# Warped input, low-rank expert feed-forward, attention pooling and language adapter

A Trainium2 kernel in raw Bass, and a series of changes to it. Each change is traced through the code, then its result is given.

The kernel handles the batch as NP pairs of images and runs a software pipeline in which the engine bodies shown compute, for index i, the warp of pair i + 1, the feed-forward of pair i and the attention tail of pair i - 1. A setup phase transposes the weights on the tensor engine, adds low-rank products in PSUM, and has the scalar engine write each result to SBUF, while the vector engine adds a low part for the jobs whose kind is not in `plain`. In the loop the tensor engine accumulates the up, low-rank and down products in named PSUM banks, the scalar engine evacuates and applies functions, and the vector engine forms low parts, warp products and residuals, while the sync engine loads expert weights, offsets and images. Counting semaphores order the engines, with waits computed from the pair index. The vector engine also orders its own dependent instructions through `dve_chain`, which `body` clears on entry and counts in `count`.

## The inputs

The reference program's inputs, by name, type and shape:

~~~text
x: float32 [64, 128, 512]
fside_Bx2_0: float32 [64, 2]
condB_angle: float32 [64]
itok_B_0_7: int32 [64]
itok_B_0_2: int32 [64]
itok_B_0_8: int32 [64]
L1_cond_wi: float32 [2048, 512]
L1_cond_wo: float32 [512, 2048]
L1_cond_common_wi_a: float32 [16, 512]
L1_cond_common_wi_b: float32 [2048, 16]
L1_cond_common_wo_a: float32 [16, 2048]
L1_cond_common_wo_b: float32 [512, 16]
L1_cond_experts_wi_a: float32 [8, 16, 512]
L1_cond_experts_wi_b: float32 [8, 2048, 16]
L1_cond_experts_wo_a: float32 [8, 16, 2048]
L1_cond_experts_wo_b: float32 [8, 512, 16]
L2_cond_W1: float32 [512, 128]
L2_cond_b1: float32 [128]
L2_cond_v: float32 [128]
L3_cond_W1: float32 [10, 512, 128]
L3_cond_b1: float32 [10, 128]
L3_cond_W2: float32 [10, 128, 512]
L3_cond_b2: float32 [10, 512]
L3_cond_gamma: float32 [10, 512]
L3_cond_beta: float32 [10, 512]
~~~

## The kernel

This version passes the check below. Parts that the changes do not touch are left out, as marked.

~~~python
import numpy as np
import concourse.bass as bass
from concourse import mybir
from contextlib import ExitStack
T = 128
D = 512
F = 2048
KT = D // 128
FT = F // 128
E, R = 8, 16
NL = 10
A = 128
ALPHA = 2.0
EPS = 1e-5
BIG = 1e30
ACT_UP = 16.0
W_UP = 64.0
PS_DOWN = 1.0 / (ACT_UP * W_UP)
RING = 8
LAG = 6
PARTS = ((0, 0), (0, 1), (1, 0))
RY = (T - 1) / D
RX = (D - 1) / T
GP = 8
NG = 8
Q = GP * GP
HALF = Q // 2
LOADED = 32
TAPS = 3
SW, SS = 76, 32
LEFT = 2 * SS
NS = (D + LEFT) // SS + 1
PADY = 5
ROWS = 144
SLOT = NS * ROWS * SW
SLOTS = 4
RUN = 4 * SW + 44
OFF_MAX = 2 * SW + 39
NT = 3 * NG
XLO, XHI = -float(LEFT), float(D)
YLO, YHI = -float(PADY), float(T)
ALU = mybir.AluOpType
ACT = mybir.ActivationFunctionType
fp32, i32, f16, bf16 = mybir.dt.float32, mybir.dt.int32, mybir.dt.float16, mybir.dt.bfloat16
def build(nc, x, fside, angle, tok_expert, tok_prompt, tok_lang, wi, wo, cwi_a, cwi_b, cwo_a, cwo_b,
          ewi_a, ewi_b, ewo_a, ewo_b, aW1, ab1, av, lW1, lb1, lW2, lb2, lgamma, lbeta, out):
    B = x.shape[0]
    NP = B // 2
    ctx = ExitStack()
    with ctx:
        def sb(name, shape, dt=fp32):
            return ctx.enter_context(nc.sbuf_tensor(name, shape, dt))
        def sem(name):
            return ctx.enter_context(nc.semaphore(name))
        def ap(handle, offset, dims):
            return bass.AP(handle.tensor, offset, dims)
        strips = nc.dram_tensor("strips", (SLOTS, NS, ROWS, SW), fp32).ap()
        ia_dram = nc.dram_tensor("ia_dram", (E, 128, KT * 4 * R), f16).ap()
        ib_dram = nc.dram_tensor("ib_dram", (E, 2, 2, R, F), f16).ap()
        oa_dram = nc.dram_tensor("oa_dram", (E, 128, FT * 2 * R), f16).ap()
        ob_dram = nc.dram_tensor("ob_dram", (E, 4, R, 2 * D), f16).ap()
        frac_dram = nc.dram_tensor("frac_dram", (B, 2 * Q), fp32).ap()
        offs_dram = nc.dram_tensor("offs_dram", (B, Q), i32).ap()
        mask_dram = nc.dram_tensor("mask_dram", (3, T, T), fp32).ap()
        group_dram = nc.dram_tensor("group_dram", (128, B, NT), fp32).ap()
        wiT = sb("wiT", [128, 2, KT, F], f16)
        woT = sb("woT", [128, 2, FT, D], f16)
        N_IA, N_OA = KT * 4 * R, FT * 2 * R
        experts = sb("experts", [128, E * (N_IA + N_OA) + 2 * F + 2 * D], f16)
        cuts_all = np.cumsum([0, E * N_IA, 2 * F, E * N_OA, 2 * D]).tolist()
        ia_all, ib_all, oa_all, ob_all = (experts[:, a:b] for a, b in zip(cuts_all[:-1], cuts_all[1:]))
        cuts_now = np.cumsum([0, 2 * N_IA, F, 2 * N_OA, 2 * D]).tolist()
        ia_now, ib_now, oa_now, ob_now = (experts[:, a:b] for a, b in zip(cuts_now[:-1], cuts_now[1:]))
        ewiaT = ia_now.rearrange("p (k t s c) -> p k t s c", k=2, t=KT, s=2)
        ewibT = ib_now
        ewoaT = oa_now.rearrange("p (k t c) -> p k t c", k=2, t=FT)
        ewobT = ob_now.rearrange("p (s d) -> p s d", s=2)
        aw1 = sb("aw1", [128, KT, A])
        ab1c = sb("ab1c", [A, 1])
        avc = sb("avc", [A, 1])
        vneg = sb("vneg", [A, T])
        lb2_parts = sb("lb2_parts", [96, D], bf16)
        ident = sb("ident", [128, 128])
        prompt_mask = sb("prompt_mask", [T, 3, T])
        is_prefix = sb("is_prefix", [128, B])
# ... lines 86 to 92 left out
        N_WIN, N_PROD, N_TAPS = 2 * NG * RUN, TAPS * TAPS * D // 2, 2 * TAPS * D
# ... lines 94 to 105 left out
        group_all = work[:, 0:B * NT].rearrange("p (b c) -> p b c", c=NT)
        frac_all = group_all[:, :, 0:2 * NG].rearrange("p b (x g) -> p b x g", x=2)
        gather_all = group_all[:, :, 2 * NG:NT].bitcast(i32)
        xs = sb("xs", [T, 2, 2, D])
        x1T = sb("x1T", [128, 2, KT, 2 * T], f16)
        hidden = sb("hidden", [128, 4, 2 * T])
        hidden_parts = sb("hidden_parts", [128, 2, RING, 2 * T], f16)
        low_i = sb("low_i", [128, 2 * T], f16)
        low_o = sb("low_o", [128, 2 * T], f16)
        x2 = sb("x2", [T, 2, 2, D])
        xT = sb("xT", [128, 2, KT, T])
        att = sb("att", [A, 2, T])
        masked = sb("masked", [T, 2, T])
        probs = sb("probs", [T, 2, T])
        probsT = sb("probsT", [T, 2, T])
        hA = att
        neg_max = sb("neg_max", [T, 2])
        row_sum = sb("row_sum", [T, 2])
        pool_scale = sb("pool_scale", [T, 2])
# ... lines 125 to 138 left out
        NA = B + 1
# ... lines 140 to 146 left out
        group = warp_sum[:, 2 * Q + 2 * NG:2 * Q + 4 * NG].rearrange("p (a g) -> p a g", a=2)
        shift = masked[:, 0, :].rearrange("p (b c) -> p b c", c=2)[:, 0:B, :]
        ids_i, ids = (t[:, :, :].rearrange("p k t -> p (k t)")[:, 0:2 * B].rearrange("p (n b) -> p n b", n=2)
                      for t in (probs, probsT))
        ids_i = ids_i.bitcast(i32)
        banks = [ctx.enter_context(nc.psum_tensor(f"bank{n}", [128, 512], fp32)) for n in range(8)]
        up_ps = [banks[0], banks[1]]
        down_ps = [banks[2], banks[3]]
        low_ps = banks[4]
        tr_ps = banks[5]
        mid_ps = banks[6]
        wide_ps = banks[7]
        in_loaded = sem("in_loaded")
        wi_in = [sem("wi_in0"), sem("wi_in1")]
        wo_in = [sem("wo_in0"), sem("wo_in1")]
        common_in = sem("common_in")
        corr_in = sem("corr_in")
        ewib_in = sem("ewib_in")
        zero_ready = sem("zero_ready")
# ... lines 166 to 194 left out
        low_i_ps = sem("low_i_ps")
        low_i_hi = sem("low_i_hi")
        low_i_ready = sem("low_i_ready")
        up_done = sem("up_done")
        hidden_hi = sem("hidden_hi")
        hidden_ready = sem("hidden_ready")
        down_done = sem("down_done")
        low_o_ps = sem("low_o_ps")
        low_o_hi = sem("low_o_hi")
        low_o_ready = sem("low_o_ready")
        ffn_done = sem("ffn_done")
        x2_ready = sem("x2_ready")
        x2T_ps = sem("x2T_ps")
        xT_ready = sem("xT_ready")
        att_ps = sem("att_ps")
        att_ready = sem("att_ready")
        score_ps = sem("score_ps")
        masked_ready = sem("masked_ready")
        probs_ready = sem("probs_ready")
# ... lines 214 to 232 left out
        expert_ob_in = sem("expert_ob_in")
        def ge(eng, s, n):
            if not isinstance(n, int) or n > 0:
                eng.wait_ge(s, n)
        def there(i, first):
            return not isinstance(i, int) or first <= i < NP + first
        room = woT[:, :, :, :].rearrange("p s t d -> p (s t d)").bitcast(fp32)
# ... lines 240 to 258 left out
        def load_wi(eng, r):
            eng.dma_start(st_wi[r % 2].rearrange("p (t d) -> p t d", t=4),
                          wi[r * 512:(r + 1) * 512, :].rearrange("(t p) d -> p t d", p=128)).then_inc(wi_in[r % 2], 16)
        def load_wo(eng, r):
            eng.dma_start(st_wo[r % 2], wo[r * 128:(r + 1) * 128, :]).then_inc(wo_in[r % 2], 16)
        jobs = ([("cwib", t) for t in range(FT // 4)] + [("cwob", 0)] + [("wi", t) for t in range(FT)]
                + [("ewia", 0), ("lb1", 0)] + [("ewoa", t) for t in range(4)] + [("ewob", 0)]
# ... lines 266 to 295 left out
        CORR = 2 + KT + 4
# ... lines 297 to 348 left out
            def load_pix(a, k, par):
                s = 2 * par + k
                ge(sp, win_used, a * 2 + (k - 3))
                sp.dma_start(frac_pix[:, s, :], frac_dram[bass.ds(a * 2 + k, 1), :].broadcast_to([128, 2 * Q])).then_inc(pix_in[s], 16)
                sp.dma_start(offs[:, s, :], offs_dram[bass.ds(a * 2 + k, 1), :]).then_inc(pix_in[s], 16)
                sp.dma_start(group_now[:, s, :], group_dram[:, bass.ds(a * 2 + k, 1), :].squeeze(1)).then_inc(pix_in[s], 16)
            def load_x(a, k, q):
                if isinstance(a, int) and a < 2:
                    ge(sp, x1_ready, a * 2 + (k - 1))
                else:
                    sp.wait_ge(x2_ready, a * 2 + (k - 3))
                sp.dma_start(xs[:, q, k, :], x[bass.ds(a * 2 + k, 1)].squeeze(0)).then_inc(x_in[k], 16)
# ... lines 361 to 372 left out
            def pick_expert(n):
                return bass.ds(sp.value_load(expert_row[0:1, bass.ds(n, 1)], min_val=0, max_val=E - 1), 1)
            def load_expert_in(a):
                ge(sp, up_done, a * FT)
                for k in range(2):
                    pick = pick_expert(a * 2 + k)
                    sp.dma_start(ewiaT[:, k].rearrange("p t s c -> p (t s c)"), ia_dram[pick].squeeze(0)).then_inc(expert_i_in, 16)
                    sp.dma_start(ewibT[k * 64:(k + 1) * 64, :], ib_dram[pick].squeeze(0).rearrange("c s r f -> (c s r) f")).then_inc(expert_i_in, 16)
            def load_expert_oa(a):
                picks = [pick_expert(a * 2 + k) for k in range(2)]
                ge(sp, down_done, a * FT)
                for k, pick in enumerate(picks):
                    sp.dma_start(ewoaT[:, k].rearrange("p t c -> p (t c)"), oa_dram[pick].squeeze(0)).then_inc(expert_oa_in, 16)
            def load_expert_ob(a):
                picks = [pick_expert(a * 2 + k) for k in range(2)]
                ge(sp, x2_ready, a * 2)
                for k, pick in enumerate(picks):
                    sp.dma_start(ob_now[k * 64:(k + 1) * 64, :], ob_dram[pick].squeeze(0).rearrange("c r d -> (c r) d")).then_inc(expert_ob_in, 16)
            def load_lang(c, k):
                lang = sp.value_load(lang_row[0:1, bass.ds(c * 2 + k, 1)], min_val=0, max_val=NL - 1)
                pick = bass.ds(lang, 1)
                sp.dma_start(lw1[:, k, :, :], lW1[pick].squeeze(0).rearrange("(t p) a -> p t a", p=128)).then_inc(lang_in[k], 16)
                sp.dma_start(lw2[:, k, :], lW2[pick].squeeze(0)).then_inc(lang_in[k], 16)
                sp.dma_start(gamma_b[:, k, :], lgamma[pick, :].broadcast_to([T, D])).then_inc(lang_in[k], 16)
            def load_mask(c, k):
                prompt = sp.value_load(prompt_row[0:1, bass.ds(c * 2 + k, 1)], min_val=0, max_val=2)
                ge(sp, probs_ready, c * 2 + (k - 1))
                sp.dma_start(masked[:, k, :], mask_dram[bass.ds(prompt, 1)].squeeze(0)).then_inc(mask_in[k], 16)
            def store(c, k):
                sp.wait_ge(y_ready, c * 2 + (k + 1))
                sp.dma_start(out[bass.ds(c * 2 + k, 1)].squeeze(0), y[:, k, :]).then_inc(stored[k], 16)
# ... lines 404 to 417 left out
            def body(i, q):
                if there(i, 0):
                    load_expert_oa(i)
                for k in range(2):
                    if there(i, -1):
                        load_x(i + 1, k, 1 - q)
                if there(i, 0):
                    load_expert_ob(i)
                for k in range(2):
                    if there(i, 1):
                        load_mask(i - 1, k)
                for k in range(2):
                    if there(i, 2):
                        store(i - 2, k)
                for k in range(2):
                    if there(i, 1):
                        load_lang(i - 1, k)
                for k in range(2):
                    if there(i, -3):
                        load_strips(i + 3, k, 1 - q)
                        if isinstance(i, int) and i == -1 and k == 1:
                            publish_experts()
                            load_expert_in(0)
                        load_pix(i + 3, k, 1 - q)
                if there(i, -1) and not (isinstance(i, int) and i == -1):
                    load_expert_in(i + 1)
# ... lines 444 to 455 left out
        def _(pool):
# ... lines 457 to 495 left out
                def link(ins):
                    count[0] += 1
                    ins.then_inc(pool_chain, 1)
                    pool.wait_ge(pool_chain, count[0])
# ... lines 500 to 508 left out
            def add_beta(c, q):
                picks = [bass.ds(pool.value_load(lang_row[0:1, bass.ds(c * 2 + k, 1)], min_val=0, max_val=NL - 1), 1)
                         for k in range(2)]
                for k, pick in enumerate(picks):
                    pool.wait_ge(adapt_read, c * 2 + (k + 1))
                    g.dma_start(x2[:, q, k, :], lbeta[pick, :].broadcast_to([T, D]), accum_op=ALU.add).then_inc(beta_in[k], 16)
            def body(i, q):
                if there(i, 2):
                    add_beta(i - 2, q)
                    deviations(i - 2)
                for k in range(2):
                    if there(i, -2):
                        gather(i + 2, k, q)
# ... lines 522 to 531 left out
        def _(dve):
            v = nc.vector
            chain = [0]
            def link(ins):
                chain[0] += 1
                ins.then_inc(set_chain, 1)
                dve.wait_ge(set_chain, chain[0])
            low_jobs = [(n, *job) for n, job in enumerate(jobs) if job[0] not in plain]
            def evacuate_low(count):
                for n, kind, t in low_jobs[:count]:
                    (high, low), src, factor = job_ends(kind, t)
                    dve.wait_ge(ev_act, n + 1)
                    if kind == "ewia":
                        pieces = [(low[c][:, m], src[:, m], high[c][:, m]) for c in range(2) for m in range(KT)]
                    elif kind == "ewoa":
                        pieces = [(low[:, m], src[:, m], high[:, m]) for m in range(4)]
                    else:
                        pieces = [(low, src, high)]
                    for low, src, high in pieces:
                        last = v.scalar_tensor_tensor(low, src, factor, high, ALU.mult, ALU.subtract)
                    last.then_inc(ev_dve, 1)
                del low_jobs[:count]
# ... lines 554 to 556 left out
            PI = 3.1415925
# ... lines 558 to 598 left out
            def floor(value, whole_i, whole, over):
                evacuate_low(1)
                link(v.tensor_copy(whole_i, value))
                link(v.tensor_copy(whole, whole_i))
                link(v.tensor_tensor(over, whole, value, ALU.is_gt))
                link(v.tensor_tensor(whole, whole, over, ALU.subtract))
            xs_flat = xs[:, 1, :, :].rearrange("p k d -> p (k d)")
            x1T_flat = x1T[:, :, :, :].rearrange("p s k t -> p (s k t)").bitcast(fp32)
            M = B * NG
# ... lines 608 to 674 left out
            def add_fractions(a, k, h, par):
                m = slice(h * D // 2, (h + 1) * D // 2)
                if h == 0:
                    dve.wait_ge(pix_in[2 * par + k], (a - par) * 24 + 48)
                for ax in range(2):
                    fg = group_now[:, 2 * par + k, ax * NG:(ax + 1) * NG]
                    fp = frac_pix[:, 2 * par + k, ax * Q + h * HALF:ax * Q + (h + 1) * HALF].rearrange("p (j i) -> p j i", i=GP)
                    v.tensor_tensor(tap_rows[:, ax, 0, m].rearrange("p (j g i) -> p j g i", g=NG, i=GP),
                                    fg.unsqueeze(1).unsqueeze(3).broadcast_to([128, GP // 2, NG, GP]),
                                    fp.unsqueeze(2).broadcast_to([128, GP // 2, NG, GP]),
                                    ALU.add).then_inc(tap_sums, 1)
            for h in range(2):
                add_fractions(0, 0, h, 0)
            def body(i, q):
                c, w = i - 1, i + 1
                ffn, tail, warp = there(i, 0), there(i, 1), there(i, -1)
                count = [0]
                def link(ins):
                    count[0] += 1
                    ins.then_inc(dve_chain, 1)
                    dve.wait_ge(dve_chain, count[0])
                def take_offsets(k, w=w, par=1 - q):
                    dve.wait_ge(pix_in[2 * par + k], (w - par) * 24 + 48)
                    count[0] += 1
                    v.tensor_copy(offs_now[:, :], offs[:, 2 * par + k, :]).then_inc(dve_chain, 1)
                def load_offsets(h, part):
                    n = LOADED // 2
                    first = h * HALF + part * n
                    v.load(regs[part * n:(part + 1) * n], offs_now[0:1, first:first + n])
                def products(k, h, start, end, w=w):
                    n = w * 2 + k
                    if h == 0 and start == 0:
                        dve.wait_ge(gathered[k], w * (16 * NG) + 16 * NG)
                    for m in range(start, end):
                        j, row = m // GP, m % GP
                        if m == 0:
                            dve.wait_ge(taps_ready, n * 2 + (h + 1))
                        at = v.snap(regs[m], min_val=0, max_val=OFF_MAX)
                        first = win[:, k, :, bass.ds(at, 1)]
                        seen = bass.AP(first.tensor, first.offset, [first.ap[0], [RUN, NG], [SW, TAPS], [1, TAPS]])
                        wx = tap[:, 1, :, h * (GP // 2) + j, :, row].rearrange("p t g -> p g t")
                        last = v.tensor_tensor(prods[:, :, :, j, :, row].rearrange("p a b g -> p g b a"), seen,
                                               wx.unsqueeze(2).broadcast_to([128, NG, TAPS, TAPS]), ALU.mult)
                    if end == HALF and h == 1:
                        last.then_inc(win_used, 1)
                        dve.wait_ge(win_used, n + 1)
                    elif end == HALF:
                        link(last)
                def sums(k, h, then=None):
                    half = slice(h * D // 2, (h + 1) * D // 2)
                    total = by_column_tap[:, 0]
                    link(v.tensor_tensor(total, total, by_column_tap[:, 1], ALU.add))
                    link(v.tensor_tensor(total, total, by_column_tap[:, 2], ALU.add))
                    v.tensor_tensor(total, total, tap_rows[:, 0, :, half], ALU.mult).then_inc(taps_used, 1)
                    if then is not None:
                        load_offsets(then, 0)
                    dve.wait_ge(taps_used, w * 4 + (k * 2 + h + 1))
                    if k == 0:
                        add_fractions(w, 1, h, 1 - q)
                    elif there(i, -2):
                        add_fractions(w + 1, 0, h, q)
                    count[0] += 1
                    v.tensor_tensor(warp_sum[:, half], total[:, 0], total[:, 1], ALU.add).then_inc(dve_chain, 1)
                    if then is not None:
                        load_offsets(then, 1)
                    dve.wait_ge(dve_chain, count[0])
                    link(v.tensor_tensor(warp_sum[:, half], warp_sum[:, half], total[:, 2], ALU.add))
                def add_warp(k):
# ... lines 743 to 747 left out
                    dve.wait_ge(x1_ready, w * 2 + (k + 1))
                def residual(k):
                    dve.wait_ge(ffn_done, c * 2 + (k + 1))
                    v.scalar_tensor_tensor(x2[:, 1 - q, k, :], down_ps[k][:, :], PS_DOWN, xs[:, 1 - q, k, :],
                                           ALU.mult, ALU.add).then_inc(x2_ready, 1)
                def low_part(out, ps, high_ready, ready):
                    for k in range(2):
                        cols = slice(k * T, (k + 1) * T)
                        high, low = (out[k * 64 + n * 32:k * 64 + (n + 1) * 32, cols] for n in range(2))
                        dve.wait_ge(high_ready, i * 2 + (k + 1))
                        v.scalar_tensor_tensor(low, ps[k * 64:k * 64 + 32, cols], ALPHA / W_UP, high,
                                               ALU.mult, ALU.subtract).then_inc(ready, 1)
                def hidden_low(g):
                    if not ffn:
                        evacuate_low(4 if g < 7 else len(jobs))
                    else:
                        f = 2 * g
                        dve.wait_ge(hidden_hi, i * FT + (f + 2))
                        v.tensor_tensor(hidden_parts[:, 1, f % RING:f % RING + 2, :], hidden[:, f % 4:f % 4 + 2, :],
                                        hidden_parts[:, 0, f % RING:f % RING + 2, :], ALU.subtract).then_inc(hidden_ready, 1)
                def x1T_low(k):
                    dve.wait_ge(x1T_hi, w * 2 + (k + 1))
                    cols = slice(k * T, (k + 1) * T)
                    v.scalar_tensor_tensor(x1T[:, 1, :, cols], up_ps[k][:, :].rearrange("p (t c) -> p t c", t=KT), ACT_UP,
                                           x1T[:, 0, :, cols], ALU.mult, ALU.subtract).then_inc(x1T_ready, 1)
                def mask_scores(k):
                    n = c * 2 + k
                    now = masked[:, k, :]
                    dve.wait_ge(mask_in[k], c * 16 + 16)
                    dve.wait_ge(score_ps, n + 1)
                    link(v.memset(neg_max[:, k:k + 1], 0.0))
                    v.tensor_tensor_reduce(out=now, in0=mid_ps[:, 0:T], in1=now, scale=1.0, scalar=3e38,
                                           op0=ALU.add, op1=ALU.min, accum_out=neg_max[:, k:k + 1]).then_inc(masked_ready, 1)
                def add_pooled(k):
# ... lines 782 to 787 left out
                    dve.wait_ge(pooled_ps, n + 1)
                    v.scalar_tensor_tensor(x3, wide_ps[:, :], ps, x3, ALU.mult, ALU.add).then_inc(x3_ready, 1)
                def adapted(k):
                    n = c * 2 + k
# ... lines 792 to 794 left out
                    v.tensor_tensor(yk, wide_ps[:, :], x2[:, 1 - q, k, :], ALU.add).then_inc(adapt_read, 1)
                def statistics(b, k):
                    yk = y[:, k, :]
                    dve.wait_ge(adapt_read, b * 2 + (k + 1))
                    link(v.bn_stats(stats[:, k, :], yk))
                    link(v.bn_aggr(mv[:, k, :], stats[:, k, :]))
                    dve.wait_ge(lang_in[k], b * 48 + 48)
                    link(v.scalar_tensor_tensor(yk, yk, mv[:, k, 0:1], gamma_b[:, k, :], ALU.subtract, ALU.mult))
                def finish(b):
                    dve.wait_ge(scale_ready, b + 1)
                    for k in range(2):
                        dve.wait_ge(beta_in[k], b * 16 + 16)
                        v.scalar_tensor_tensor(y[:, k, :], y[:, k, :], rstd[:, k:k + 1], x2[:, q, k, :],
                                               ALU.mult, ALU.add).then_inc(y_ready, 1)
                def guess_deviations():
                    link(v.tensor_scalar(var_eps[:, :], mv[:, :, 1], EPS, None, ALU.add))
                    link(v.tensor_scalar(guess_i[:, :], var_eps[:, :].bitcast(i32), 1, None, ALU.arith_shift_right))
                    v.tensor_scalar(rstd[:, :].bitcast(i32), guess_i[:, :], -1.0, float(0x5F3759DF), ALU.mult, ALU.add).then_inc(guess_ready, 1)
                dve.sem_clear(dve_chain)
                ahead = there(i, -2)
                if isinstance(i, int) and i == -1:
                    take_offsets(0)
                    dve.wait_ge(dve_chain, count[0])
                    for part in range(2):
                        load_offsets(0, part)
                    products(0, 0, 0, 16)
                if warp:
                    products(0, 0, 16, 24)
                if ffn:
                    low_part(low_i, mid_ps, low_i_hi, low_i_ready)
                if there(i, 2):
                    statistics(i - 2, 1)
                if tail:
                    for k in range(2):
                        residual(k)
                if there(i, 2):
                    guess_deviations()
                if warp:
                    products(0, 0, 24, HALF)
                hidden_low(0)
                if warp:
                    sums(0, 0, 1)
                hidden_low(1)
                if tail:
                    mask_scores(0)
                if there(i, 2):
                    finish(i - 2)
                if tail:
                    mask_scores(1)
                if warp:
                    products(0, 1, 0, 8)
                hidden_low(2)
                if warp:
                    products(0, 1, 8, HALF)
                    take_offsets(1)
                    sums(0, 1, 0)
                hidden_low(3)
                if tail:
# ... lines 853 to 877 left out
                if warp:
                    x1T_low(0)
                if tail:
                    adapted(1)
                if warp:
                    x1T_low(1)
                if tail:
                    statistics(c, 0)
                if ahead:
                    products(0, 0, 0, 16, w + 1)
                if ffn:
                    low_part(low_o, low_ps, low_o_hi, low_o_ready)
            for i in range(-1, 4):
                body(i, i % 2)
            with dve.Fori(2, NP // 2 - 1) as i:
                for q in range(2):
                    body(i * 2 + q, q)
            for i in range(NP - 2, NP + 2):
                body(i, i % 2)
        @block.scalar
        def _(act):
            s = nc.scalar
            act.wait_ge(set_ready, 2)
            s.activation(sincos[:, :, :], trig[:, :, :], ACT.Sin).then_inc(sin_ready, 1)
            tap_rows = taps.rearrange("p (x t m) -> p x t m", x=2, t=TAPS)
            def hat(a, k, h):
                n = a * 2 + k
                before, mid, after = (tap_rows[:, :, t, h * D // 2:(h + 1) * D // 2] for t in range(TAPS))
                act.wait_ge(tap_sums, n * 4 + (h * 2 + 2))
                s.activation(mid, before, ACT.Abs).then_inc(hat_mid, 1)
                s.activation(after, before, ACT.Relu)
                act.wait_ge(hat_mid, n * 2 + (h + 1))
                s.activation(mid, mid, ACT.Identity, scale=-1.0, bias=one[:, 0:1])
                s.activation(before, before, ACT.Relu, scale=-1.0).then_inc(taps_ready, 1)
            hats_after = {15: [(0, 0, 0), (0, 0, 1)], 27: [(0, 1, 0)], 35: [(0, 1, 1)], splits[-1]: [(1, 0, 0)]}
            for n, job in enumerate(jobs):
                dst, src, factor = job_ends(*job)
                act.wait_ge(pe_set, n + 1)
                for high in dst[0] if job[0] == "ewia" else [dst[0]]:
                    last = s.activation(high, src, ACT.Copy, scale=factor)
# ... lines 918 to 923 left out
                elif job == ("wi", 8):
                    act.wait_ge(strips_zero, 16 * -(-per // 2048))
                    load_wo(act, 0)
                elif job == ("wi", 15):
                    load_wo(act, 1)
                elif job in (("wo", (0, 3)), ("wo", (1, 3))):
                    load_wo(act, 2 + job[1][0])
            act.wait_ge(corr_in, 16 * CORR)
            def body(i, q):
                c, w = i - 1, i + 1
                ffn, tail, warp = there(i, 0), there(i, 1), there(i, -1)
                def copy_T(k, filled):
                    act.wait_ge(filled, c * 2 + (k + 1))
                    s.activation(xT[:, k, :, :].rearrange("p t c -> p (t c)"), tr_ps[:, :], ACT.Copy).then_inc(xT_ready, 1)
                def attend(k):
                    act.wait_ge(att_ps, c * 2 + (k + 1))
                    s.activation(att[:, k, :], mid_ps[:, 0:T], ACT.Tanh, bias=ab1c[:, 0:1]).then_inc(att_ready, 1)
                def exponentials(k):
                    act.wait_ge(masked_ready, c * 2 + (k + 1))
                    s.activation(probs[:, k, :], masked[:, k, :], ACT.Exp, bias=neg_max[:, k:k + 1], scale=-1.0,
                                 accum_out=row_sum[:, k:k + 1]).then_inc(probs_ready, 1)
                def copy_probs(k):
                    act.wait_ge(probsT_ps, c * 2 + (k + 1))
                    s.activation(probsT[:, k, :], mid_ps[:, 0:T], ACT.Copy).then_inc(probsT_ready, 1)
                def adapter_relu(k):
                    act.wait_ge(h_ps, c * 2 + (k + 1))
                    s.activation(hA[:, k, :], mid_ps[:, 0:T], ACT.Relu, bias=lb1_now[:, k:k + 1]).then_inc(h_ready, 1)
                steps = {2: [(copy_T, 0, x2T_ps)], 3: [(copy_T, 1, x2T_ps), (attend, 0)], 4: [(attend, 1)],
                         6: [(exponentials, 0)], 7: [(exponentials, 1)], 8: [(copy_probs, 0)], 9: [(copy_probs, 1)],
                         11: [(copy_T, 0, x3T_ps)], 12: [(copy_T, 1, x3T_ps)],
                         13: [(adapter_relu, 0)], 14: [(adapter_relu, 1)]}
                act.sem_clear(act_chain)
                ge(act, h_ready, c * 2)
                ge(act, adapt_ps, c * 2)
                if tail:
                    s.activation(lb1_now[:, :], lb1_img[:, bass.ds(c * 2, 2)], ACT.Copy).then_inc(act_chain, 1)
                    s.activation(lang_now[:, :, :], lang_hot[0:96, bass.ds(c * 2, 2)].unsqueeze(2).broadcast_to([96, 2, T]),
                                 ACT.Copy).then_inc(lang_ready, 1)
                    act.wait_ge(act_chain, 1)
                def project(out, ps, filled, ready):
                    act.wait_ge(filled, i + 1)
                    for k in range(2):
                        rows, cols = slice(k * 64, k * 64 + 32), slice(k * T, (k + 1) * T)
                        s.activation(out[rows, cols], ps[rows, cols], ACT.Copy, scale=ALPHA / W_UP).then_inc(ready, 1)
                if ffn:
                    project(low_i, mid_ps, low_i_ps, low_i_hi)
                hats = {}
                if warp and not (isinstance(i, int) and i == -1):
                    hats = {5: (i + 1, 0, 1), 8: (i + 1, 1, 0), 11: (i + 1, 1, 1)}
                    if there(i, -2):
                        hats[15] = (i + 2, 0, 0)
                for f in range(FT):
                    if ffn:
                        act.wait_ge(up_done, i * FT + (f + 1))
                        ge(act, hidden_ready, i * (FT // 2) + (f // 2 - 1))
                        s.activation(hidden[:, f % 4, :], up_ps[f % 2][:, 0:2 * T], ACT.Relu, scale=1.0 / W_UP)
# ... lines 980 to 984 left out
                            step[0](*step[1:])
                    if f in hats:
                        hat(*hats[f])
                if warp:
                    for k in range(2):
                        act.wait_ge(x1T_ps, w * 2 + (k + 1))
                        s.activation(x1T[:, 0, :, k * T:(k + 1) * T], up_ps[k][:, :].rearrange("p (t c) -> p t c", t=KT),
                                     ACT.Copy, scale=ACT_UP).then_inc(x1T_hi, 1)
                if ffn:
                    project(low_o, low_ps, low_o_ps, low_o_hi)
            for i in range(-1, 4):
                body(i, i % 2)
            with act.Fori(1, NP // 4 - 1) as i:
                for n in range(4):
                    body(i * 4 + n, n % 2)
            for i in range(NP - 4, NP + 2):
                body(i, i % 2)
        @block.tensor
        def _(pe):
            t = nc.tensor
            def transposes(dst, src, width=128):
                for n in range(4):
                    last = t.transpose(dst[:, n * 128:(n + 1) * 128], src(n), ident[:, :])
                return last
            def tile(n):
                return slice(n * 128, (n + 1) * 128)
            def images(k):
                return slice(k * T, (k + 1) * T)
            pe.wait_ge(consts_ready, 12)
            pe.wait_ge(common_in, 16 * 7)
            for n, (kind, j) in enumerate(jobs):
# ... lines 1016 to 1022 left out
                    st = st_cwib if kind == "cwib" else st_cwob
                    last = transposes(b[0:R, :], lambda m: st[:, 4 * j + m, :])
                elif kind == "wi":
                    if j % 4 == 0:
                        pe.wait_ge(wi_in[j // 4 % 2], 16 * (j // 8 + 1))
                    if j == 0:
                        pe.wait_ge(ev_act, 5)
                    for m in range(KT):
                        at = (j % 4) * D + m * 128
                        t.matmul(b[:, tile(m)], st_wi[j // 4 % 2][:, at:at + 128], ident[:, :], start=True, stop=False)
                        last = t.matmul(b[:, tile(m)], st_cwia[:, tile(m)], cwibT[j // 4][:, tile(j % 4)], start=False, stop=True)
                elif kind == "ewia":
                    pe.wait_ge(corr_in, 16 * CORR)
                    last = transposes(b, lambda m: st_ewia[:, tile(m)])
                elif kind == "lb1":
                    pe.wait_ge(set_ready, 3)
                    last = t.matmul(b[:, 0:B], st_lb1, lang_hot[0:NL, :], start=True, stop=True)
                elif kind == "ewoa":
                    last = transposes(b, lambda m: st_ewoa[:, tile(4 * j + m)])
                elif kind == "ewob":
                    last = transposes(b, lambda m: st_ewob[:, m].rearrange("p e r -> p (e r)"))
                elif kind == "ewib":
                    if j == 0:
                        pe.wait_ge(ewib_in, 16 * FT)
                    last = transposes(b, lambda m: st_ewib[:, 4 * j + m].rearrange("p e r -> p (e r)"))
                else:
                    dt, j = j
                    if j == 0:
                        pe.wait_ge(wo_in[dt % 2], 16 * (dt // 2 + 1))
                    for m in range(4):
                        at = (4 * j + m) * 128
                        t.matmul(b[:, tile(m)], st_wo[dt % 2][:, at:at + 128], ident[:, :], start=True, stop=False)
                        last = t.matmul(b[:, tile(m)], st_cwoa[j][:, tile(m)], cwobT[:, tile(dt)], start=False, stop=True)
                last.then_inc(pe_set, 1)
            pe.wait_ge(ev_dve, splits[-1])
            pe.wait_ge(set_ready, 4)
            def body(i, q):
                c, w = i - 1, i + 1
                ffn, tail, warp = there(i, 0), there(i, 1), there(i, -1)
                def x2_T(k):
                    n = c * 2 + k
                    pe.wait_ge(x2_ready, n + 1)
                    ge(pe, xT_ready, c * 4 + k)
                    transposes(tr_ps, lambda m: x2[:, 1 - q, k, tile(m)]).then_inc(x2T_ps, 1)
                def att_in(k):
                    n = c * 2 + k
# ... lines 1069 to 1076 left out
                def scores(k):
                    n = c * 2 + k
                    pe.wait_ge(att_ready, n + 1 if k else n + 2)
                    if k:
                        pe.wait_ge(masked_ready, n)
                    t.matmul(mid_ps[:, 0:T], vneg[:, :], att[:, k, :], start=True, stop=True).then_inc(score_ps, 1)
                def probs_T(k):
                    n = c * 2 + k
# ... lines 1085 to 1087 left out
                    else:
                        pe.wait_ge(masked_ready, n + 2)
                    t.transpose(mid_ps[:, 0:T], probs[:, k, :], ident[:, :]).then_inc(probsT_ps, 1)
                def pooled(k):
                    n = c * 2 + k
# ... lines 1093 to 1095 left out
                    else:
                        ge(pe, adapt_read, n)
                    t.matmul(wide_ps[:, :], probsT[:, k, :], x2[:, 1 - q, k, :], start=True, stop=True).then_inc(pooled_ps, 1)
                def x3_T(k):
                    n = c * 2 + k
                    pe.wait_ge(x3_ready, n + 1)
                    pe.wait_ge(xT_ready, c * 4 + (k + 2))
                    transposes(tr_ps, lambda m: x2[:, 1 - q, k, tile(m)]).then_inc(x3T_ps, 1)
                def adapter_in(k):
                    n = c * 2 + k
# ... lines 1106 to 1114 left out
                def adapter_out(k):
# ... lines 1116 to 1122 left out
                    pe.wait_ge(lang_ready, c + 1)
                    t.matmul(wide_ps[:, :], lang_now[:, k, :], lb2_parts[:, :], start=False, stop=True).then_inc(adapt_ps, 1)
                steps = {2: [(x2_T, 0)], 3: [(x2_T, 1), (att_in, 0)], 4: [(att_in, 1)], 5: [(scores, 0)], 6: [(scores, 1)],
                         8: [(probs_T, 0)], 9: [(probs_T, 1), (pooled, 0)], 10: [(pooled, 1)], 11: [(x3_T, 0)],
                         12: [(x3_T, 1)], 13: [(adapter_in, 0)], 14: [(adapter_in, 1), (adapter_out, 0)]}
                def up_main(f):
                    b = up_ps[f % 2]
                    if f >= 2:
                        pe.wait_ge(hidden_hi, i * FT + (f - 1))
                    for m in range(KT):
                        for ws, xs_ in PARTS:
                            t.matmul(b[:, 0:2 * T], wiT[:, ws, m, tile(f)], x1T[:, xs_, m, :],
                                     start=(m == 0 and ws + xs_ == 0), stop=False)
                def up_low(f):
                    if f == 0:
                        pe.wait_ge(low_i_ready, i * 2 + 2)
                    t.matmul(up_ps[f % 2][:, 0:2 * T], ewibT[:, tile(f)], low_i[:, :], start=False, stop=True).then_inc(up_done, 1)
                def down_low():
                    for k in range(2):
                        pe.wait_ge(low_o_ready, c * 2 + (k + 1))
                        if k == 0:
                            pe.wait_ge(expert_ob_in, c * 32 + 32)
                        for ws in range(2):
                            last = t.matmul(down_ps[k][:, :], low_o[:, images(k)], ewobT[:, ws, :],
                                            start=False, stop=(ws == 1))
                        last.then_inc(ffn_done, 1)
                def down(f):
                    pe.wait_ge(hidden_ready, i * (FT // 2) + (f // 2 + 1))
                    if f == 0:
                        ge(pe, x2_ready, i * 2)
                        pe.wait_ge(expert_oa_in, i * 32 + 32)
                    first, end = (f == 0), (f == FT - 1)
                    for k in range(2):
                        for hs in range(2):
                            low = t.matmul(low_ps[k * 64:k * 64 + 2 * R, images(k)], ewoaT[:, k, f, :], hidden_parts[:, hs, f % RING, k * T:(k + 1) * T],
                                           start=(first and hs == 0), stop=(end and hs == 1))
                    if end:
                        low.then_inc(low_o_ps, 1)
                    for k in range(2):
                        for n, (hs, ws) in enumerate(PARTS):
                            last = t.matmul(down_ps[k][:, :], hidden_parts[:, hs, f % RING, k * T:(k + 1) * T], woT[:, ws, f, :],
                                            start=(first and n == 0), stop=False)
                    last.then_inc(down_done, 1)
                if ffn:
                    pe.wait_ge(x1T_ready, i * 2 + 2)
# ... lines 1168 to 1191 left out
                def x1_T(k):
                    ge(pe, hidden_hi, w * FT)
                    pe.wait_ge(x1_ready, w * 2 + (k + 1))
                    transposes(up_ps[k], lambda m: xs[:, 1 - q, k, tile(m)]).then_inc(x1T_ps, 1)
                if ffn:
                    for f in range(FT - LAG, FT - LAG + 2):
# ... lines 1198 to 1216 left out
_INS = ['x', 'fside_Bx2_0', 'condB_angle', 'itok_B_0_7', 'itok_B_0_2', 'itok_B_0_8', 'L1_cond_wi', 'L1_cond_wo',
# ... lines 1218 to 1221 left out
def kernel(**inputs):
# ... lines 1223 to 1226 left out
    for name in _INS:
        a = np.ascontiguousarray(inputs[name])
        arrays[f"in_{name}_dram"] = a
        args.append(nc.dram_tensor(f"in_{name}_dram", a.shape, mybir.dt.from_np(a.dtype), kind="ExternalInput").ap())
    shape = inputs["x"].shape
    out = nc.dram_tensor("out_0_dram", tuple(shape), fp32, kind="ExternalOutput").ap()
# ... lines 1233 to 1235 left out
~~~

## The check

Each version is built for the chip and then run in the instruction-level simulator with its race detector on. The run must end, and the outputs must be finite and agree with the reference within bounds. A version can fail by a data race (a PSUM bank conflict among them), a semaphore race, a deadlock, NaN or inf, wrong values, a read of memory that it has not written, or a refusal by the build. The simulator fills memory that was never written with NaN and refuses most reads of bytes that still belong to an earlier tile.

## Change 1, to the kernel above

~~~diff
--- before.py
+++ after.py
@@ -1029,7 +1029,7 @@
                         pe.wait_ge(ev_act, 5)
                     for m in range(KT):
                         at = (j % 4) * D + m * 128
-                        t.matmul(b[:, tile(m)], st_wi[j // 4 % 2][:, at:at + 128], ident[:, :], start=True, stop=False)
+                        t.matmul(b[:, tile(m)], st_wi[j // 4 % 2][:, at:at + 128], ident[:, :], is_transpose=True, start=True, stop=False)
                         last = t.matmul(b[:, tile(m)], st_cwia[:, tile(m)], cwibT[j // 4][:, tile(j % 4)], start=False, stop=True)
                 elif kind == "ewia":
                     pe.wait_ge(corr_in, 16 * CORR)
~~~

The change sets `is_transpose=True` on the identity matmuls that move `st_wi` into `b` in the `wi` setup jobs, leaving their flags as they were. Two things are to be checked: whether the transposed fp32 tile reaches `b` with values and layout equal to the identity product, and whether the following `st_cwia` matmul with `start=False` adds onto that tile rather than replacing it.

The changed line keeps its operands: `st_wi[j // 4 % 2][:, at:at + 128]` is stationary, `ident[:, :]` is moving, and `b[:, tile(m)]` is a 128 by 128 output. A matmul gives lhsT.T @ rhs, which with the identity is the transposed tile. Transpose mode takes the data and the identity in the same roles, as `t.transpose(..., src(n), ident[:, :])` does in `transposes`, and writes the input dtype uncast. Four-byte data enters an fp32 bank, so the word pairing of 1- and 2-byte transposes does not arise. Values and layout agree.

`start=True` clears the written-bits of the bank and the output then sets its own. The Trainium skill (PSUM — Partial Sum Buffer) states that an fp32 transpose sets the bit on its outputs, while a bf16 one did not. The `st_cwia` matmul names the same 128 columns with `start=False`, finds the bits set and adds. The next `m` clears bits, never data, and matmuls complete in program order, so finished tiles stand when `last.then_inc(pe_set, 1)` fires.

Verdict: it passes the check.

Result: the version passed the check.

## Change 2, to the kernel above

~~~diff
--- before.py
+++ after.py
@@ -1051,7 +1051,7 @@
                         pe.wait_ge(wo_in[dt % 2], 16 * (dt // 2 + 1))
                     for m in range(4):
                         at = (4 * j + m) * 128
-                        t.matmul(b[:, tile(m)], st_wo[dt % 2][:, at:at + 128], ident[:, :], start=True, stop=False)
+                        t.matmul(b[:, tile(m)], st_wo[dt % 2][:, at:at + 128], ident[:, :], is_transpose=True, start=True, stop=False)
                         last = t.matmul(b[:, tile(m)], st_cwoa[j][:, tile(m)], cwobT[:, tile(dt)], start=False, stop=True)
                 last.then_inc(pe_set, 1)
             pe.wait_ge(ev_dve, splits[-1])
~~~

The change sets `is_transpose=True` on the identity matmuls that move `st_wo` into `b` in the `wo` setup jobs. Two things are to be checked: whether the written-bits left on `b` by each transpose make the `st_cwoa` matmul with `start=False` accumulate, and whether each transpose's `start=True` leaves the finished sums in the other tiles of the same bank intact.

For each `m` the code issues two instructions on `b[:, tile(m)]`: the transpose of `st_wo[dt % 2][:, at:at + 128]` with `start=True`, then the `st_cwoa[j][:, tile(m)]` product with `start=False`. The staged data and `ident` are 4-byte and so is the bank. A 4-byte transpose marks its output columns as written in each quadrant that its output touches, here all four; only 1- and 2-byte transposes leave them unmarked. The second instruction covers the same 128 columns and 128 partitions, so every element has its bit set and is added to.

The four tiles fill one bank: columns 0-127, 128-255, 256-383 and 384-511. The transpose for `m` = 1 clears bits over all 512 columns, including tile 0, but the clear leaves data alone. Tile 0's `st_cwoa` product came earlier in program order and matmuls complete in that order, so tile 0 needs no bit any more. The same holds for tiles 1 and 2. `pe_set` is still raised by the product of `m` = 3, so the evacuation sees four complete sums.

Verdict: it passes the check.

Result: the version passed the check.

## Change 3, on top of change 1

~~~diff
--- before.py
+++ after.py
@@ -685,7 +685,7 @@
                                     ALU.add).then_inc(tap_sums, 1)
             for h in range(2):
                 add_fractions(0, 0, h, 0)
-            def body(i, q):
+            def body(i, q, first=True, second=True):
                 c, w = i - 1, i + 1
                 ffn, tail, warp = there(i, 0), there(i, 1), there(i, -1)
                 count = [0]
@@ -812,35 +812,38 @@
                     v.tensor_scalar(rstd[:, :].bitcast(i32), guess_i[:, :], -1.0, float(0x5F3759DF), ALU.mult, ALU.add).then_inc(guess_ready, 1)
                 dve.sem_clear(dve_chain)
                 ahead = there(i, -2)
-                if isinstance(i, int) and i == -1:
-                    take_offsets(0)
-                    dve.wait_ge(dve_chain, count[0])
-                    for part in range(2):
-                        load_offsets(0, part)
-                    products(0, 0, 0, 16)
-                if warp:
-                    products(0, 0, 16, 24)
-                if ffn:
-                    low_part(low_i, mid_ps, low_i_hi, low_i_ready)
-                if there(i, 2):
-                    statistics(i - 2, 1)
-                if tail:
-                    for k in range(2):
-                        residual(k)
-                if there(i, 2):
-                    guess_deviations()
-                if warp:
-                    products(0, 0, 24, HALF)
-                hidden_low(0)
-                if warp:
-                    sums(0, 0, 1)
-                hidden_low(1)
-                if tail:
-                    mask_scores(0)
-                if there(i, 2):
-                    finish(i - 2)
-                if tail:
-                    mask_scores(1)
+                if first:
+                    if isinstance(i, int) and i == -1:
+                        take_offsets(0)
+                        dve.wait_ge(dve_chain, count[0])
+                        for part in range(2):
+                            load_offsets(0, part)
+                        products(0, 0, 0, 16)
+                    if warp:
+                        products(0, 0, 16, 24)
+                    if ffn:
+                        low_part(low_i, mid_ps, low_i_hi, low_i_ready)
+                    if there(i, 2):
+                        statistics(i - 2, 1)
+                    if tail:
+                        for k in range(2):
+                            residual(k)
+                    if there(i, 2):
+                        guess_deviations()
+                    if warp:
+                        products(0, 0, 24, HALF)
+                    hidden_low(0)
+                    if warp:
+                        sums(0, 0, 1)
+                    hidden_low(1)
+                    if tail:
+                        mask_scores(0)
+                    if there(i, 2):
+                        finish(i - 2)
+                    if tail:
+                        mask_scores(1)
+                if not second:
+                    return
                 if warp:
                     products(0, 1, 0, 8)
                 hidden_low(2)
@@ -887,11 +890,14 @@
                     products(0, 0, 0, 16, w + 1)
                 if ffn:
                     low_part(low_o, low_ps, low_o_hi, low_o_ready)
-            for i in range(-1, 4):
+            for i in range(-1, 3):
                 body(i, i % 2)
+            body(3, 1, second=False)
             with dve.Fori(2, NP // 2 - 1) as i:
-                for q in range(2):
-                    body(i * 2 + q, q)
+                body(i * 2 - 1, 1, first=False)
+                body(i * 2, 0)
+                body(i * 2 + 1, 1, second=False)
+            body(NP - 3, 1, first=False)
             for i in range(NP - 2, NP + 2):
                 body(i, i % 2)
         @block.scalar
@@ -1051,7 +1057,7 @@
                         pe.wait_ge(wo_in[dt % 2], 16 * (dt // 2 + 1))
                     for m in range(4):
                         at = (4 * j + m) * 128
-                        t.matmul(b[:, tile(m)], st_wo[dt % 2][:, at:at + 128], ident[:, :], start=True, stop=False)
+                        t.matmul(b[:, tile(m)], st_wo[dt % 2][:, at:at + 128], ident[:, :], is_transpose=True, start=True, stop=False)
                         last = t.matmul(b[:, tile(m)], st_cwoa[j][:, tile(m)], cwobT[:, tile(dt)], start=False, stop=True)
                 last.then_inc(pe_set, 1)
             pe.wait_ge(ev_dve, splits[-1])
~~~

The change splits the vector engine's `body` into two halves, moves the `Fori` boundary between them, and makes the `st_wo` identity matmuls transposes. Two things are to be checked: whether every half runs exactly once per pair and in order across the loop's edges, and whether `dve_chain` waits in a separately traced half match its increments after the added `sem_clear`.

`for i in range(-1, 3)` runs pairs -1 to 2 whole, and `body(3, 1, second=False)` runs the first half of pair 3. The `Fori` index goes from 2 to `NP // 2 - 2`; a trip runs the second half of 2i - 1, all of 2i, and the first half of 2i + 1. Trip 2 closes pair 3 and opens 5, trip 3 closes 5, and the last trip opens `NP - 3`, which `body(NP - 3, 1, first=False)` closes before `range(NP - 2, NP + 2)`. Odd pairs get `q` = 1 throughout. Each half runs once, in order.

Every call sets `count = [0]` and clears `dve_chain`. In the first half `link` waits for its own increment at once, and the `warp_sum` add in `sums` is followed by `dve.wait_ge(dve_chain, count[0])`. The last chain increment is the `memset` in `mask_scores(1)`, also waited for. The second half therefore clears a semaphore with nothing outstanding and counts again from 0.

The `st_wo` transposes are 4-byte, so they set the written-bits that the `st_cwoa` products need in order to add.

Verdict: it passes the check.

Result: the version passed the check.

## Change 4, on top of change 3

~~~diff
--- before.py
+++ after.py
@@ -69,11 +69,11 @@
         experts = sb("experts", [128, E * (N_IA + N_OA) + 2 * F + 2 * D], f16)
         cuts_all = np.cumsum([0, E * N_IA, 2 * F, E * N_OA, 2 * D]).tolist()
         ia_all, ib_all, oa_all, ob_all = (experts[:, a:b] for a, b in zip(cuts_all[:-1], cuts_all[1:]))
-        cuts_now = np.cumsum([0, 2 * N_IA, F, 2 * N_OA, 2 * D]).tolist()
+        cuts_now = np.cumsum([0, 2 * N_IA, F, 2 * N_OA + 96, 2 * D]).tolist()
         ia_now, ib_now, oa_now, ob_now = (experts[:, a:b] for a, b in zip(cuts_now[:-1], cuts_now[1:]))
         ewiaT = ia_now.rearrange("p (k t s c) -> p k t s c", k=2, t=KT, s=2)
         ewibT = ib_now
-        ewoaT = oa_now.rearrange("p (k t c) -> p k t c", k=2, t=FT)
+        ewoaT = oa_now[:, 0:2 * N_OA].rearrange("p (k t c) -> p k t c", k=2, t=FT)
         ewobT = ob_now.rearrange("p (s d) -> p s d", s=2)
         aw1 = sb("aw1", [128, KT, A])
         ab1c = sb("ab1c", [A, 1])
@@ -112,6 +112,7 @@
         hidden_parts = sb("hidden_parts", [128, 2, RING, 2 * T], f16)
         low_i = sb("low_i", [128, 2 * T], f16)
         low_o = sb("low_o", [128, 2 * T], f16)
+        low_sum = sb("low_sum", [128, 2 * T])
         x2 = sb("x2", [T, 2, 2, D])
         xT = sb("xT", [128, 2, KT, T])
         att = sb("att", [A, 2, T])
@@ -153,6 +154,7 @@
         up_ps = [banks[0], banks[1]]
         down_ps = [banks[2], banks[3]]
         low_ps = banks[4]
+        low_by = low_ps[:, :].rearrange("p (k s t) -> p k s t", k=2, s=2)
         tr_ps = banks[5]
         mid_ps = banks[6]
         wide_ps = banks[7]
@@ -201,6 +203,8 @@
         down_done = sem("down_done")
         low_o_ps = sem("low_o_ps")
         low_o_hi = sem("low_o_hi")
+        low_copy = sem("low_copy")
+        low_sum_ready = sem("low_sum_ready")
         low_o_ready = sem("low_o_ready")
         ffn_done = sem("ffn_done")
         x2_ready = sem("x2_ready")
@@ -757,6 +761,11 @@
                         dve.wait_ge(high_ready, i * 2 + (k + 1))
                         v.scalar_tensor_tensor(low, ps[k * 64:k * 64 + 32, cols], ALPHA / W_UP, high,
                                                ALU.mult, ALU.subtract).then_inc(ready, 1)
+                def sum_low():
+                    for k in range(2):
+                        dve.wait_ge(low_copy, i * 2 + (k + 1))
+                        now = low_sum[k * 64:k * 64 + 32, k * T:(k + 1) * T]
+                        v.tensor_tensor(now, now, low_by[0:32, k, 1], ALU.add).then_inc(low_sum_ready, 1)
                 def hidden_low(g):
                     if not ffn:
                         evacuate_low(4 if g < 7 else len(jobs))
@@ -887,9 +896,13 @@
                 if tail:
                     statistics(c, 0)
                 if ahead:
-                    products(0, 0, 0, 16, w + 1)
+                    products(0, 0, 0, 10, w + 1)
                 if ffn:
-                    low_part(low_o, low_ps, low_o_hi, low_o_ready)
+                    sum_low()
+                if ahead:
+                    products(0, 0, 10, 16, w + 1)
+                if ffn:
+                    low_part(low_o, low_sum, low_o_hi, low_o_ready)
             for i in range(-1, 3):
                 body(i, i % 2)
             body(3, 1, second=False)
@@ -966,9 +979,9 @@
                     s.activation(lang_now[:, :, :], lang_hot[0:96, bass.ds(c * 2, 2)].unsqueeze(2).broadcast_to([96, 2, T]),
                                  ACT.Copy).then_inc(lang_ready, 1)
                     act.wait_ge(act_chain, 1)
-                def project(out, ps, filled, ready):
-                    act.wait_ge(filled, i + 1)
+                def project(out, ps, filled, ready, per=1):
                     for k in range(2):
+                        act.wait_ge(filled, i * per + (1 + k * (per - 1)))
                         rows, cols = slice(k * 64, k * 64 + 32), slice(k * T, (k + 1) * T)
                         s.activation(out[rows, cols], ps[rows, cols], ACT.Copy, scale=ALPHA / W_UP).then_inc(ready, 1)
                 if ffn:
@@ -997,7 +1010,10 @@
                         s.activation(x1T[:, 0, :, k * T:(k + 1) * T], up_ps[k][:, :].rearrange("p (t c) -> p t c", t=KT),
                                      ACT.Copy, scale=ACT_UP).then_inc(x1T_hi, 1)
                 if ffn:
-                    project(low_o, low_ps, low_o_ps, low_o_hi)
+                    act.wait_ge(low_o_ps, i + 1)
+                    for k in range(2):
+                        s.activation(low_sum[k * 64:k * 64 + 32, k * T:(k + 1) * T], low_by[0:32, k, 0], ACT.Copy).then_inc(low_copy, 1)
+                    project(low_o, low_sum, low_sum_ready, low_o_hi, 2)
             for i in range(-1, 4):
                 body(i, i % 2)
             with act.Fori(1, NP // 4 - 1) as i:
@@ -1156,12 +1172,13 @@
                     pe.wait_ge(hidden_ready, i * (FT // 2) + (f // 2 + 1))
                     if f == 0:
                         ge(pe, x2_ready, i * 2)
+                        ge(pe, low_sum_ready, i * 2)
                         pe.wait_ge(expert_oa_in, i * 32 + 32)
                     first, end = (f == 0), (f == FT - 1)
                     for k in range(2):
-                        for hs in range(2):
-                            low = t.matmul(low_ps[k * 64:k * 64 + 2 * R, images(k)], ewoaT[:, k, f, :], hidden_parts[:, hs, f % RING, k * T:(k + 1) * T],
-                                           start=(first and hs == 0), stop=(end and hs == 1))
+                        at = (k * FT + f) * 2 * R
+                        low = t.matmul(low_by[:, k], oa_now[:, at:at + 128], hidden_parts[:, :, f % RING, k * T:(k + 1) * T],
+                                       start=(first and k == 0), stop=(end and k == 1))
                     if end:
                         low.then_inc(low_o_ps, 1)
                     for k in range(2):
~~~

The change computes the down-side low-rank products with 128-column weights into `low_by` and sums their halves through `low_sum`. Two things are to be checked: whether the scalar and vector engines' accesses to the `low_ps` bank are kept apart while `sum_low` waits on `low_copy` per image, and whether `start` on `k == 0` alone makes the `k == 1` columns begin afresh.

After `act.wait_ge(low_o_ps, i + 1)` the scalar engine copies `low_by[0:32, k, 0]` for `k` = 0 and then `k` = 1 with no wait between, each adding 1 to `low_copy`. In `sum_low` the vector engine waits for `i * 2 + (k + 1)`. For pair 0 and `k` = 0 that is 1, reached when the first copy ends. It then reads `low_by[0:32, 0, 1]`, columns 128-255, while the scalar engine may be reading `low_by[0:32, 1, 0]`, columns 256-383. Both are partitions 0-31 of `banks[4]`, and the count 1 says nothing about the second copy.

The Trainium skill (PSUM — Partial Sum Buffer) states that two engines on one bank and quadrant collide even when both read and the bytes differ, and that the reads can return wrong data. The accesses are unordered: a data race, harmful on the chip too.

The other place holds. At `f` = 0, `k` = 0 the output spans 128 partitions, so `start` clears the bits of all 512 columns in four quadrants, and the `k` = 1 matmul overwrites columns 256-511.

Verdict: it fails with a data race.

Result: the version failed with a data race.

~~~text
PsumBankConflict: PSUM bank conflict (core 0): DVE READ(bank4) and the earlier Activation READ(bank4) both use PSUM bank 4, partitions 0-31, and nothing orders them: the earlier instruction is Activation instruction #132 and engine DVE is only synchronized with Activation instructions through #131. Two engines may not access one 2048-byte PSUM bank within the same 32-partition quadrant at the same time, reads included and whether or not their bytes overlap (here partitions 0-31 on Activation and 0-31 on DVE): the bank is one single-ported RAM per partition and the hardware does not arbitrate. On trn2 the NEFF runs to completion and NRT reports TRAINIUM_NC_ERROR_TYPE_PSUM_COLLISION (NRT_EXEC_COMPLETED_WITH_ERR, code 1004), a colliding read can return corrupted data and a colliding Activation or DVE write is mostly dropped; measured for every pairing of a PE write, an Activation read or write and a DVE read or write in one block, clean across quadrants and across banks. Order the two with a semaphore wait, or put them on different banks. (neuron-cc's scheduler fences such pairs, in a pass concourse does not run; Tile serializes the accesses to each PSUM bank.)
[cut]
~~~

## Change 5, on top of change 3

~~~diff
--- before.py
+++ after.py
@@ -69,11 +69,11 @@
         experts = sb("experts", [128, E * (N_IA + N_OA) + 2 * F + 2 * D], f16)
         cuts_all = np.cumsum([0, E * N_IA, 2 * F, E * N_OA, 2 * D]).tolist()
         ia_all, ib_all, oa_all, ob_all = (experts[:, a:b] for a, b in zip(cuts_all[:-1], cuts_all[1:]))
-        cuts_now = np.cumsum([0, 2 * N_IA, F, 2 * N_OA, 2 * D]).tolist()
+        cuts_now = np.cumsum([0, 2 * N_IA, F, 2 * N_OA + 96, 2 * D]).tolist()
         ia_now, ib_now, oa_now, ob_now = (experts[:, a:b] for a, b in zip(cuts_now[:-1], cuts_now[1:]))
         ewiaT = ia_now.rearrange("p (k t s c) -> p k t s c", k=2, t=KT, s=2)
         ewibT = ib_now
-        ewoaT = oa_now.rearrange("p (k t c) -> p k t c", k=2, t=FT)
+        ewoaT = oa_now[:, 0:2 * N_OA].rearrange("p (k t c) -> p k t c", k=2, t=FT)
         ewobT = ob_now.rearrange("p (s d) -> p s d", s=2)
         aw1 = sb("aw1", [128, KT, A])
         ab1c = sb("ab1c", [A, 1])
@@ -112,6 +112,7 @@
         hidden_parts = sb("hidden_parts", [128, 2, RING, 2 * T], f16)
         low_i = sb("low_i", [128, 2 * T], f16)
         low_o = sb("low_o", [128, 2 * T], f16)
+        low_sum = sb("low_sum", [128, 2 * T])
         x2 = sb("x2", [T, 2, 2, D])
         xT = sb("xT", [128, 2, KT, T])
         att = sb("att", [A, 2, T])
@@ -153,6 +154,7 @@
         up_ps = [banks[0], banks[1]]
         down_ps = [banks[2], banks[3]]
         low_ps = banks[4]
+        low_by = low_ps[:, :].rearrange("p (k s t) -> p k s t", k=2, s=2)
         tr_ps = banks[5]
         mid_ps = banks[6]
         wide_ps = banks[7]
@@ -201,6 +203,8 @@
         down_done = sem("down_done")
         low_o_ps = sem("low_o_ps")
         low_o_hi = sem("low_o_hi")
+        low_copy = sem("low_copy")
+        low_sum_ready = sem("low_sum_ready")
         low_o_ready = sem("low_o_ready")
         ffn_done = sem("ffn_done")
         x2_ready = sem("x2_ready")
@@ -757,6 +761,11 @@
                         dve.wait_ge(high_ready, i * 2 + (k + 1))
                         v.scalar_tensor_tensor(low, ps[k * 64:k * 64 + 32, cols], ALPHA / W_UP, high,
                                                ALU.mult, ALU.subtract).then_inc(ready, 1)
+                def sum_low():
+                    for k in range(2):
+                        dve.wait_ge(low_copy, i * 2 + 2)
+                        now = low_sum[k * 64:k * 64 + 32, k * T:(k + 1) * T]
+                        v.tensor_tensor(now, now, low_by[0:32, k, 1], ALU.add).then_inc(low_sum_ready, 1)
                 def hidden_low(g):
                     if not ffn:
                         evacuate_low(4 if g < 7 else len(jobs))
@@ -887,9 +896,13 @@
                 if tail:
                     statistics(c, 0)
                 if ahead:
-                    products(0, 0, 0, 16, w + 1)
+                    products(0, 0, 0, 10, w + 1)
                 if ffn:
-                    low_part(low_o, low_ps, low_o_hi, low_o_ready)
+                    sum_low()
+                if ahead:
+                    products(0, 0, 10, 16, w + 1)
+                if ffn:
+                    low_part(low_o, low_sum, low_o_hi, low_o_ready)
             for i in range(-1, 3):
                 body(i, i % 2)
             body(3, 1, second=False)
@@ -966,9 +979,9 @@
                     s.activation(lang_now[:, :, :], lang_hot[0:96, bass.ds(c * 2, 2)].unsqueeze(2).broadcast_to([96, 2, T]),
                                  ACT.Copy).then_inc(lang_ready, 1)
                     act.wait_ge(act_chain, 1)
-                def project(out, ps, filled, ready):
-                    act.wait_ge(filled, i + 1)
+                def project(out, ps, filled, ready, per=1):
                     for k in range(2):
+                        act.wait_ge(filled, i * per + (1 + k * (per - 1)))
                         rows, cols = slice(k * 64, k * 64 + 32), slice(k * T, (k + 1) * T)
                         s.activation(out[rows, cols], ps[rows, cols], ACT.Copy, scale=ALPHA / W_UP).then_inc(ready, 1)
                 if ffn:
@@ -997,7 +1010,10 @@
                         s.activation(x1T[:, 0, :, k * T:(k + 1) * T], up_ps[k][:, :].rearrange("p (t c) -> p t c", t=KT),
                                      ACT.Copy, scale=ACT_UP).then_inc(x1T_hi, 1)
                 if ffn:
-                    project(low_o, low_ps, low_o_ps, low_o_hi)
+                    act.wait_ge(low_o_ps, i + 1)
+                    for k in range(2):
+                        s.activation(low_sum[k * 64:k * 64 + 32, k * T:(k + 1) * T], low_by[0:32, k, 0], ACT.Copy).then_inc(low_copy, 1)
+                    project(low_o, low_sum, low_sum_ready, low_o_hi, 2)
             for i in range(-1, 4):
                 body(i, i % 2)
             with act.Fori(1, NP // 4 - 1) as i:
@@ -1156,12 +1172,13 @@
                     pe.wait_ge(hidden_ready, i * (FT // 2) + (f // 2 + 1))
                     if f == 0:
                         ge(pe, x2_ready, i * 2)
+                        ge(pe, low_sum_ready, i * 2)
                         pe.wait_ge(expert_oa_in, i * 32 + 32)
                     first, end = (f == 0), (f == FT - 1)
                     for k in range(2):
-                        for hs in range(2):
-                            low = t.matmul(low_ps[k * 64:k * 64 + 2 * R, images(k)], ewoaT[:, k, f, :], hidden_parts[:, hs, f % RING, k * T:(k + 1) * T],
-                                           start=(first and hs == 0), stop=(end and hs == 1))
+                        at = (k * FT + f) * 2 * R
+                        low = t.matmul(low_by[:, k], oa_now[:, at:at + 128], hidden_parts[:, :, f % RING, k * T:(k + 1) * T],
+                                       start=(first and k == 0), stop=(end and k == 1))
                     if end:
                         low.then_inc(low_o_ps, 1)
                     for k in range(2):
~~~

The change computes the down-side low-rank products with 128-column weights into `low_by` and adds their halves in `low_sum` after both scalar copies. Two things are to be checked: whether the columns `at:at + 128` of `oa_now`, padding included, are written and stable at every matmul, and whether `low_copy` and `low_sum_ready` keep all three engines' accesses to the `low_ps` bank apart.

`N_OA` is 512, so `oa_now` is `experts[:, 2560:3680]`, and the largest `at` is 31 * 32 = 992, ending at 1120, its width. `load_expert_oa` fills 0:1024: the tensor engine waits for `i * 32 + 32`, both loads, and the next loads wait for `down_done` at `a * FT`. The padding, `experts[:, 3584:3680]`, lies in `ib_all` (2048:6144), the `2 * F` columns on `E * R` = 128 partitions that setup fills from the `ewib` transposes. Loop loads write 0:3584 and 3680:4704, so it stays put. Columns from `at + 32` on feed only partitions 32-127, and both readers take `low_by[0:32]`.

The `low` matmul of `f` = 15, `k` = 1 raises `low_o_ps`. Both scalar copies follow, bringing `low_copy` to `i * 2 + 2`; each `sum_low` read waits for that count, so no copy is in flight. The two reads bring `low_sum_ready` to `i * 2 + 2`, exactly what the next pair's `ge(pe, low_sum_ready, i * 2)` asks before `start` clears the bank. `project` and `low_part` then read `low_sum`, in SBUF.

Verdict: it passes the check.

Result: the version passed the check.
